# Graph tensor-product message passing with residual and layer normalization

A Trainium2 kernel in raw Bass, and a series of changes to it. Each change is traced through the code, then its result is given.

The kernel pads 400000 edges to 784 batches of 512 and runs them in 196 iterations of four. The Pool queue gathers node rows, the tensor engine computes the edge weights, the scalar engine applies the rectifier, scales the rows and builds one-hot windows, and the vector engine forms the messages. The tensor engine multiplies the messages by the one-hot windows into PSUM, and the vector engine adds each 64-node window into `acc`; a flag, `general`, selects a slower per-edge path when a batch does not fit its window. Ten node steps then fold `acc` with the self-interaction in PSUM, add the residual and normalize each row. Every order between engines comes from explicit semaphores and waits, and so do most orders between dependent instructions of one engine; the slow path's adds use `dve.drain()`.

## The reference

~~~python
import numpy as np
import jax
import jax.numpy as jnp
def _softmax(x, axis=-1):
    return jax.nn.softmax(x, axis=axis)
def _gelu(x):
    return jax.nn.gelu(x, approximate=True)
def _silu(x):
    return jax.nn.silu(x)
def _sigmoid(x):
    return jax.nn.sigmoid(x)
def _layernorm(x, axis=-1, eps=1e-05):
    m = jnp.mean(x, axis=axis, keepdims=True)
    v = jnp.var(x, axis=axis, keepdims=True)
    return (x - m) / jnp.sqrt(v + eps)
def _scatter_add(tgt, idx, src, axis=0):
    return tgt.at[idx].add(src)
def _segment_sum(src, seg, n):
    return jax.ops.segment_sum(src, seg, n)
kernel_name = 'mk_gnn_resnorm_d1_gnn_r8_656762'
def setup_inputs(seed: int=0):
    np.random.seed(seed)
    _w = jnp.asarray
    def _rec_inputs():
        import jax
        import jax.numpy as jnp
        _gk = jax.random.key(seed)
        x = -0.0005121 + 1.001 * jax.random.normal(jax.random.fold_in(_gk, 1), (12500, 32), jnp.float32)
        src = jax.random.randint(jax.random.fold_in(_gk, 2), (400000,), 0, 12500, jnp.int32)
        dst = jnp.minimum((12500 * jax.random.uniform(jax.random.fold_in(_gk, 3), (400000,)) ** 2.0).astype(jnp.int32), 99999)
        _o = jnp.argsort(dst, stable=True)
        src = src[_o]
        dst = dst[_o]
        edge_attr_32 = 0.000216709 + 1.00012 * jax.random.normal(jax.random.fold_in(_gk, 11), (400000, 32), jnp.float32)
        edge_attr_4 = 0.000714719 + 1.00021 * jax.random.normal(jax.random.fold_in(_gk, 12), (400000, 4), jnp.float32)
        return (x, src, dst, edge_attr_32, edge_attr_4)
    x, src, dst, edge_attr_32, edge_attr_4 = _rec_inputs()
    def _L0_gnn_setup():
        import jax, jax.numpy as jnp
        import numpy as np
        MUL = 8
        N_NODES = 12500
        N_EDGES = 100000
        EDGE_DIM = 32
        MLP_DIM = 64
        W_NUMEL = 4 * MUL * MUL
        ALPHA = 0.25
        C110 = 1.0 / np.sqrt(3.0)
        SI_SCALE = 1.0 / np.sqrt(MUL)
        key = jax.random.key(seed)
        ks = jax.random.split(key, 10)
        node_attr = jax.random.normal(ks[0], (N_NODES, 4 * MUL), dtype=jnp.float32)
        edge_index = jax.random.randint(ks[1], (2, N_EDGES), 0, N_NODES, dtype=jnp.int64)
        edge_sh = jax.random.normal(ks[2], (N_EDGES, 4), dtype=jnp.float32)
        edge_feat = jax.random.normal(ks[3], (N_EDGES, EDGE_DIM), dtype=jnp.float32)
        W1 = jax.random.normal(ks[4], (EDGE_DIM, MLP_DIM), dtype=jnp.float32) / np.sqrt(EDGE_DIM)
        b1 = jnp.zeros((MLP_DIM,), dtype=jnp.float32)
        W2 = jax.random.normal(ks[5], (MLP_DIM, W_NUMEL), dtype=jnp.float32) / np.sqrt(MLP_DIM)
        b2 = jnp.zeros((W_NUMEL,), dtype=jnp.float32)
        si_w0 = jax.random.normal(ks[6], (MUL, MUL), dtype=jnp.float32)
        si_w1 = jax.random.normal(ks[7], (MUL, MUL), dtype=jnp.float32)
        return {'node_attr': node_attr, 'edge_index': edge_index, 'edge_sh': edge_sh, 'edge_feat': edge_feat, 'W1': W1, 'b1': b1, 'W2': W2, 'b2': b2, 'si_w0': si_w0, 'si_w1': si_w1}
    _L0_gnn_all = _L0_gnn_setup()
    _L0_gnn_in = {k: v for k, v in _L0_gnn_all.items() if k in ('W1', 'b1', 'W2', 'b2', 'si_w0', 'si_w1')}
    del _L0_gnn_all
    return {'x': x, 'src': src, 'dst': dst, 'edge_attr_32': edge_attr_32, 'edge_attr_4': edge_attr_4, 'L0_gnn_W1': _L0_gnn_in['W1'], 'L0_gnn_b1': _L0_gnn_in['b1'], 'L0_gnn_W2': _L0_gnn_in['W2'], 'L0_gnn_b2': _L0_gnn_in['b2'], 'L0_gnn_si_w0': _L0_gnn_in['si_w0'], 'L0_gnn_si_w1': _L0_gnn_in['si_w1']}
def reference(x, src, dst, edge_attr_32, edge_attr_4, L0_gnn_W1, L0_gnn_b1, L0_gnn_W2, L0_gnn_b2, L0_gnn_si_w0, L0_gnn_si_w1):
    import jax
    import jax.numpy as jnp
    def _L0_gnn_ref(node_attr, edge_index, edge_sh, edge_feat, W1, b1, W2, b2, si_w0, si_w1):
        import jax, jax.numpy as jnp
        import numpy as np
        MUL = 8
        N_NODES = 12500
        N_EDGES = 100000
        EDGE_DIM = 32
        MLP_DIM = 64
        W_NUMEL = 4 * MUL * MUL
        ALPHA = 0.25
        C110 = 1.0 / np.sqrt(3.0)
        SI_SCALE = 1.0 / np.sqrt(MUL)
        n = node_attr.shape[0]
        e = edge_sh.shape[0]
        h = jax.nn.relu(edge_feat @ W1 + b1)
        w = (h @ W2 + b2).reshape(e, 4, MUL, MUL)
        w_000, w_011, w_101, w_110 = (w[:, 0], w[:, 1], w[:, 2], w[:, 3])
        s = node_attr[:, :MUL]
        v = node_attr[:, MUL:].reshape(n, MUL, 3)
        src, dst = (edge_index[0], edge_index[1])
        s_e = s[src]
        v_e = v[src]
        sh0 = edge_sh[:, 0]
        sh1 = edge_sh[:, 1:4]
        m0 = ALPHA * (jnp.einsum('ei,eio->eo', s_e * sh0[:, None], w_000) + C110 * jnp.einsum('eim,em,eio->eo', v_e, sh1, w_110))
        m1 = ALPHA * (jnp.einsum('ei,em,eio->eom', s_e, sh1, w_011) + jnp.einsum('eim,eio->eom', v_e * sh0[:, None, None], w_101))
        out0 = jax.ops.segment_sum(m0, dst, num_segments=n)
        out1 = jax.ops.segment_sum(m1.reshape(e, MUL * 3), dst, num_segments=n).reshape(n, MUL, 3)
        out0 = out0 + SI_SCALE * (s @ si_w0)
        out1 = out1 + SI_SCALE * jnp.einsum('nim,io->nom', v, si_w1)
        return jnp.concatenate([out0, out1.reshape(n, MUL * 3)], axis=-1)
    edge_index = jnp.stack([src, dst])
    x = _layernorm(x + _L0_gnn_ref(x, edge_index, edge_attr_4, edge_attr_32, L0_gnn_W1, L0_gnn_b1, L0_gnn_W2, L0_gnn_b2, L0_gnn_si_w0, L0_gnn_si_w1), axis=-1)
    return x
_drawn_inputs = setup_inputs
def setup_inputs(seed=0):
    import zlib
    import numpy as np
    out = dict(_drawn_inputs(seed))
    spreads = {'L0_gnn_b1': (0.0, 0.1), 'L0_gnn_b2': (0.0, 0.1)}
    factors = {}
    for name, (base, spread) in spreads.items():
        noise = np.random.default_rng([zlib.crc32(name.encode()), seed]).standard_normal(out[name].shape)
        drawn = base * np.exp(spread * noise) if base else spread * noise
        out[name] = jnp.asarray(drawn.astype(out[name].dtype))
    for name, factor in factors.items():
        out[name] = (out[name] * factor).astype(out[name].dtype)
    return out
~~~

## The kernel

This version passes the check below.

~~~python
from contextlib import ExitStack
import concourse.bass as bass
from concourse import mybir
P = 128
F32 = mybir.dt.float32
I32 = mybir.dt.int32
ALU = mybir.AluOpType
ACT = mybir.ActivationFunctionType
AX_X = mybir.AxisListType.X
MUL = 8
TILES = 4
BATCH = TILES * P
UNROLL = 4
LOAD = 2
WINDOW = 64
HALF = MUL // 2 * MUL
NODE_J = 10
NODE_STEP = NODE_J * P
ALPHA = 0.25
EPS = 1e-5
W101, W000, W110, W011, W_ALL = 0, 64, 128, 192, 256
S_COL, ROW = 3 * MUL, 4 * MUL
B_COL = ROW
T_COL = 5 * HALF
MSG = T_COL + 3 * MUL
CHUNK_B = MSG - P
C_EYE, C_IOTA, C_FOLD_A, C_FOLD_B, C_ALL = 0, 128, 192, 224, 256
def at_least(eng, sem, value):
    if not isinstance(value, int) or value > 0:
        eng.wait_ge(sem, value)
def build(nc, x_rows, x_nodes, x_cols, src, dst, dst_first, dst_rows, feat, sh, w1, b1, w2, b2,
          self_in_w, consts, out):
    n_nodes = out.shape[0]
    n_batches = dst_first.shape[1]
    n_iters = n_batches // UNROLL
    n_steps = x_nodes.shape[0] // NODE_STEP
    nodes_pad = n_steps * NODE_STEP
    assert n_batches % UNROLL == 0 and n_iters >= 3 and n_steps >= 2
    assert nodes_pad >= n_nodes + WINDOW
    last_rows = n_nodes - (n_steps - 1) * NODE_STEP
    assert last_rows % NODE_J == 0
    with ExitStack() as ctx:
        def sb(name, shape, dt=F32):
            return ctx.enter_context(nc.sbuf_tensor(name, shape, dt))
        def psum(name, shape):
            return ctx.enter_context(nc.psum_tensor(name, shape, F32))
        def sem(name):
            return ctx.enter_context(nc.semaphore(name))
        cst = sb("cst", [P, C_ALL])
        w1_sb = sb("w1_sb", [32, 64])
        b1_sb = sb("b1_sb", [64, 1])
        w2_sb = sb("w2_sb", [65, W_ALL])
        self_w = sb("self_w", [32, 32])
        self_ws = sb("self_ws", [32, 32])
        zero_row = sb("zero_row", [P, 1])
        one_col = sb("one_col", [P, 1])
        eps_col = sb("eps_col", [P, 1])
        dst_sb = sb("dst_sb", [P, n_batches * TILES], I32)
        first_sb = sb("first_sb", [P, n_batches], I32)
        neg_local = sb("neg_local", [P, n_batches * TILES])
        span = sb("span", [P, 4])
        worst = sb("worst", [1, 2])
        general = sb("general", [1, 1], I32)
        src_slot = [sb(f"src_slot{s}", [P, LOAD * TILES], I32) for s in range(2)]
        feat_slot = [sb(f"feat_slot{s}", [32, LOAD * BATCH]) for s in range(2)]
        sh_slot = [sb(f"sh_slot{s}", [P, LOAD, TILES, 4]) for s in range(2)]
        rows = sb("rows", [P, UNROLL, TILES, ROW])
        hidden = [sb(f"hidden{s}", [65, BATCH]) for s in range(2)]
        inputs = [sb(f"inputs{s}", [P, TILES, ROW + MUL]) for s in range(2)]
        v_sh1 = sb("v_sh1", [P, TILES, 3, MUL])
        prod = sb("prod", [P, TILES, 5, MUL * MUL])
        prod_s = sb("prod_s", [P, TILES, MUL, MUL])
        sum_s = sb("sum_s", [P, TILES, MUL])
        msg = [sb(f"msg{s}", [P, TILES, MSG]) for s in range(2)]
        dist = sb("dist", [P, TILES, WINDOW])
        onehot = [sb(f"onehot{s}", [P, TILES, WINDOW]) for s in range(2)]
        acc = sb("acc", [P, 2, nodes_pad])
        stage = [sb(f"stage{s}", [P, 2, NODE_J, P]) for s in range(2)]
        xc_sb = [sb(f"xc_sb{s}", [32, NODE_STEP]) for s in range(2)]
        xn_sb = [sb(f"xn_sb{s}", [P, NODE_J, ROW]) for s in range(2)]
        res = sb("res", [P, NODE_J, ROW])
        cen = sb("cen", [P, NODE_J, ROW])
        sqr = sb("sqr", [P, NODE_J, ROW])
        mean = sb("mean", [P, 2, NODE_J])
        std = sb("std", [P, 3, NODE_J])
        y_sb = [sb(f"y_sb{s}", [P, NODE_J, ROW]) for s in range(2)]
        hid_ps = [psum(f"hid_ps{s}", [64, BATCH]) for s in range(2)]
        w_ps = [psum(f"w_ps{s}", [P, TILES, W_ALL]) for s in range(2)]
        win_ps = psum("win_ps", [P, 2, 512])
        consts_in = sem("consts_in")
        dst_in = sem("dst_in")
        self_in = sem("self_in")
        src_in = [sem(f"src_in{s}") for s in range(2)]
        feat_in = [sem(f"feat_in{s}") for s in range(2)]
        sh_in = [sem(f"sh_in{s}") for s in range(2)]
        gathered = [sem(f"gathered{u}") for u in range(UNROLL)]
        zeroed = sem("zeroed")
        acc_zeroed = sem("acc_zeroed")
        checked = sem("checked")
        flag_ready = sem("flag_ready")
        viol_ready = sem("viol_ready")
        viol_row = sem("viol_row")
        hid_ready = sem("hid_ready")
        relu_done = sem("relu_done")
        w_ready = sem("w_ready")
        scaled = sem("scaled")
        dist_done = sem("dist_done")
        onehot_ready = sem("onehot_ready")
        v_sh1_done = sem("v_sh1_done")
        prod_v_done = sem("prod_v_done")
        b_done = sem("b_done")
        prod_s_done = sem("prod_s_done")
        prods_done = sem("prods_done")
        sum_s_done = sem("sum_s_done")
        halves_done = sem("halves_done")
        msg_ready = sem("msg_ready")
        scattered = sem("scattered")
        acc_done = sem("acc_done")
        added = sem("added")
        staged = sem("staged")
        nodes_in = [sem(f"nodes_in{s}") for s in range(2)]
        folded = sem("folded")
        norm = sem("norm")
        squared = sem("squared")
        rooted = sem("rooted")
        y_ready = sem("y_ready")
        y_out = [sem(f"y_out{s}") for s in range(2)]
        block = ctx.enter_context(nc.Block())
        def eye(n):
            return cst[:, C_EYE:C_EYE + n]
        iota = cst[:, C_IOTA:C_IOTA + WINDOW]
        def iterations(eng, step):
            step(0, True, False)
            with eng.Fori(1, n_iters - 1) as i:
                step(i, False, False)
            step(n_iters - 1, False, True)
        def node_steps(eng, step):
            with eng.Fori(0, n_steps - 3, 2) as k:
                step(k, 0, False)
                step(k + 1, 1, False)
            step(n_steps - 2, 0, False)
            step(n_steps - 1, 1, True)
        @block.sync
        def _(sp):
            def load_src(k, s):
                w = LOAD * TILES
                sp.dma_start(src_slot[s][:, :], src[:, bass.ds(k * w, w)]).then_inc(src_in[s], 16)
            def load_edges(k, s):
                w = LOAD * BATCH
                sp.dma_start(feat_slot[s][:, :], feat[:, bass.ds(k * w, w)]).then_inc(feat_in[s], 16)
                w = LOAD * TILES * 4
                sp.dma_start(sh_slot[s][:, :, :, :].rearrange("p b t c -> p (b t c)"),
                             sh[:, bass.ds(k * w, w)]).then_inc(sh_in[s], 16)
            load_src(0, 0)
            load_src(1, 1)
            sp.dma_start(dst_sb[:, :], dst).then_inc(dst_in, 16)
            sp.dma_start(first_sb[:, :], dst_first.broadcast_to([P, n_batches])).then_inc(dst_in, 16)
            for to, what in ((cst[:, :], consts), (w1_sb[:, :], w1), (b1_sb[:, :], b1),
                             (w2_sb[0:64, :], w2), (w2_sb[64:65, :], b2)):
                sp.dma_start(to, what).then_inc(consts_in, 16)
            load_edges(0, 0)
            sp.dma_start(self_w[:, :], self_in_w).then_inc(self_in, 16)
            def free_edges(n):
                at_least(sp, hid_ready, n)
                at_least(sp, msg_ready, n)
            def step(i):
                sp.wait_ge(gathered[0], 64 * i + 64)
                sp.wait_ge(gathered[1], 64 * i + 64)
                load_src(2 * i + 2, 0)
                free_edges(4 * i)
                load_edges(2 * i + 1, 1)
                sp.wait_ge(gathered[2], 64 * i + 64)
                sp.wait_ge(gathered[3], 64 * i + 64)
                load_src(2 * i + 3, 1)
                free_edges(4 * i + 2)
                load_edges(2 * i + 2, 0)
            step(0)
            with sp.Fori(1, n_iters - 1) as i:
                step(i)
            free_edges(n_batches - 4)
            load_edges(2 * n_iters - 1, 1)
            def nodes(k, s, last):
                if isinstance(k, int) and k < 2:
                    pass
                elif True:
                    sp.wait_ge(norm, 4 * k - 4)
                    sp.wait_ge(folded, k - 1)
                sp.dma_start(xc_sb[s][:, :], x_cols[:, bass.ds(k * NODE_STEP, NODE_STEP)]).then_inc(nodes_in[s], 16)
                sp.dma_start(xn_sb[s][:, :, :].rearrange("p j c -> p (j c)"),
                             x_nodes[bass.ds(k * NODE_STEP, NODE_STEP), :].rearrange("(p j) c -> p (j c)", p=P)
                             ).then_inc(nodes_in[s], 16)
            def results(k, s, last):
                sp.wait_ge(y_ready, k + 1)
                n = last_rows if last else NODE_STEP
                sp.dma_start(out[bass.ds(k * NODE_STEP, n), :].rearrange("(p j) c -> p (j c)", j=NODE_J),
                             y_sb[s][0:n // NODE_J, :, :].rearrange("p j c -> p (j c)")).then_inc(y_out[s], 16)
            nodes(0, 0, False)
            nodes(1, 1, False)
            with sp.Fori(0, n_steps - 3, 2) as k:
                results(k, 0, False)
                nodes(k + 2, 0, False)
                results(k + 1, 1, False)
                nodes(k + 3, 1, False)
            results(n_steps - 2, 0, False)
            results(n_steps - 1, 1, True)
            sp.wait_ge(y_out[0], 16 * (n_steps // 2))
            sp.wait_ge(y_out[1], 16 * (n_steps // 2))
        @block.gpsimd
        def _(pool):
            def step(i, first, last):
                for u in range(UNROLL):
                    if u % LOAD == 0:
                        pool.wait_ge(src_in[u // LOAD], 16 * i + 16)
                    at_least(pool, scaled, 4 * i + u - 3)
                    at_least(pool, prods_done, 4 * i + u - 3)
                    for t in range(TILES):
                        at = (u % LOAD) * TILES + t
                        pool.indirect_dma_start(
                            out=rows[:, u, t, :], out_offset=None, in_=x_rows,
                            in_offset=bass.IndirectOffsetOnAxis(ap=src_slot[u // LOAD][:, at:at + 1], axis=0),
                        ).then_inc(gathered[u], 16)
            iterations(pool, step)
        @block.tensor
        def _(pe):
            def hidden_layer(i, u):
                i, u = i + u // UNROLL, u % UNROLL
                slot = u // LOAD
                pe.wait_ge(feat_in[slot], 16 * i + 16)
                at_least(pe, relu_done, 4 * i + u - 1)
                at = (u % LOAD) * BATCH
                pe.matmul(hid_ps[u % 2][:, :], w1_sb[:, :], feat_slot[slot][:, at:at + BATCH],
                          start=True, stop=True).then_inc(hid_ready, 1)
            def edge_weights(i, u):
                i, u = i + u // UNROLL, u % UNROLL
                pe.wait_ge(relu_done, 4 * i + u + 1)
                at_least(pe, prods_done, 4 * i + u - 1)
                for t in range(TILES):
                    mm = pe.matmul(w_ps[u % 2][:, t, :], hidden[u % 2][:, t * P:(t + 1) * P],
                                   w2_sb[:, :], start=True, stop=True)
                mm.then_inc(w_ready, 1)
            def scatter(i, u, slow):
                m, hot = msg[u % 2], onehot[u % 2]
                pe.wait_ge(msg_ready, 4 * i + u + 1)
                if slow:
                    at_least(pe, acc_done, 4 * i + u)
                    for t in range(TILES):
                        to = win_ps[:, t // 2, (t % 2) * 256:(t % 2) * 256 + 256]
                        pe.matmul(to[:, 0:P], m[:, t, 0:P], eye(P), start=True, stop=True)
                        mm = pe.matmul(to[0:CHUNK_B, P:2 * P], m[:, t, P:MSG], eye(P), start=True, stop=True)
                    mm.then_inc(scattered, 1)
                    return
                pe.wait_ge(onehot_ready, 4 * i + u + 1)
                at_least(pe, acc_done, 4 * i + u - 1)
                for t in range(TILES):
                    pe.matmul(win_ps[:, u % 2, 0:WINDOW], m[:, t, 0:P], hot[:, t, :],
                              start=(t == 0), stop=(t == TILES - 1))
                for t in range(TILES):
                    mm = pe.matmul(win_ps[0:CHUNK_B, u % 2, WINDOW:2 * WINDOW], m[:, t, P:MSG], hot[:, t, :],
                                   start=(t == 0), stop=(t == TILES - 1))
                mm.then_inc(scattered, 1)
            def edges(slow):
                pe.wait_ge(consts_in, 16 * 5)
                pe.wait_ge(zeroed, 3)
                hidden_layer(0, 0)
                edge_weights(0, 0)
                hidden_layer(0, 1)
                def step(i, first, last):
                    for u in range(UNROLL):
                        if not last or u + 1 < UNROLL:
                            edge_weights(i, u + 1)
                        if not last or u + 2 < UNROLL:
                            hidden_layer(i, u + 2)
                        scatter(i, u, slow)
                iterations(pe, step)
            pe.wait_ge(consts_in, 16 * 5)
            pe.wait_ge(viol_ready, 1)
            pe.matmul(win_ps[0:1, 0, 0:P], span[:, 3:4], eye(P), start=True, stop=True).then_inc(viol_row, 1)
            pe.wait_ge(flag_ready, 1)
            flag = pe.value_load(general[0:1, 0:1], min_val=0, max_val=1)
            with pe.If(flag == 0):
                edges(False)
            with pe.Else():
                edges(True)
            def fold(k, s, last):
                pe.wait_ge(staged, k + 1)
                pe.wait_ge(nodes_in[s], 16 * (k - s) + 32)
                if not (isinstance(k, int) and k < 2):
                    pe.wait_ge(norm, 4 * k - 7)
                for j in range(NODE_J):
                    to = hid_fold[s][:, j, :]
                    pe.matmul(to, stage[s][:, 0, j, :], cst[:, C_FOLD_A:C_FOLD_A + ROW], start=True, stop=False)
                    pe.matmul(to, stage[s][0:CHUNK_B, 1, j, :], cst[0:CHUNK_B, C_FOLD_B:C_FOLD_B + ROW],
                              start=False, stop=False)
                    mm = pe.matmul(to, xc_sb[s][:, j:NODE_STEP:NODE_J], self_ws[:, :], start=False, stop=True)
                mm.then_inc(folded, 1)
            hid_fold = [w_ps[s][:, 0:2, :].rearrange("p t c -> p (t c)")[:, 0:NODE_J * ROW]
                        .rearrange("p (j c) -> p j c", c=ROW) for s in range(2)]
            pe.wait_ge(checked, 6)
            fold(0, 0, False)
            fold(1, 1, False)
            with pe.Fori(2, n_steps - 1, 2) as k:
                fold(k, 0, False)
                fold(k + 1, 1, False)
        @block.scalar
        def _(act):
            act.wait_ge(zeroed, 1)
            act.activation(acc[:, 1, :], zero_row[:, 0:1].broadcast_to([P, nodes_pad]), ACT.Copy).then_inc(acc_zeroed, 1)
            def relu(i, u):
                i, u = i + u // UNROLL, u % UNROLL
                act.wait_ge(hid_ready, 4 * i + u + 1)
                at_least(act, w_ready, 4 * i + u - 1)
                act.activation(hidden[u % 2][0:64, :], hid_ps[u % 2][:, :], ACT.Relu,
                               bias=b1_sb[:, 0:1]).then_inc(relu_done, 1)
            def scale_rows(i, u):
                i, u = i + u // UNROLL, u % UNROLL
                act.wait_ge(gathered[u], 64 * i + 64)
                if u % LOAD == 0:
                    act.wait_ge(sh_in[u // LOAD], 16 * i + 16)
                at_least(act, prods_done, 4 * i + u - 1)
                for t in range(TILES):
                    op = act.activation(inputs[u % 2][:, t, 0:ROW], rows[:, u, t, :], ACT.Copy,
                                        scale=sh_slot[u // LOAD][:, u % LOAD, t, 0:1])
                op.then_inc(scaled, 1)
            def distances(i, u):
                at_least(act, onehot_ready, 4 * i + u)
                for t in range(TILES):
                    op = act.activation(dist[:, t, :], iota, ACT.Abs,
                                        bias=neg_local[:, bass.ds((4 * i + u) * TILES + t, 1)])
                op.then_inc(dist_done, 1)
            def one_hot(i, u):
                act.wait_ge(dist_done, 4 * i + u + 1)
                at_least(act, scattered, 4 * i + u - 1)
                act.activation(onehot[u % 2][:, :, :], dist[:, :, :], ACT.Relu,
                               bias=one_col[:, 0:1], scale=-1.0).then_inc(onehot_ready, 1)
            def edges(slow):
                act.wait_ge(consts_in, 16 * 5)
                relu(0, 0)
                scale_rows(0, 0)
                def step(i, first, last):
                    for u in range(UNROLL):
                        more = not last or u + 1 < UNROLL
                        if more:
                            relu(i, u + 1)
                        if not slow:
                            distances(i, u)
                        if more:
                            scale_rows(i, u + 1)
                        if not slow:
                            one_hot(i, u)
                iterations(act, step)
            act.wait_ge(flag_ready, 1)
            flag = act.value_load(general[0:1, 0:1], min_val=0, max_val=1)
            with act.If(flag == 0):
                edges(False)
            with act.Else():
                edges(True)
            def stage_nodes(k, s, last):
                if not (isinstance(k, int) and k < 2):
                    act.wait_ge(folded, k - 1)
                act.activation(stage[s][:, :, :, :],
                               acc[:, :, bass.ds(k * NODE_STEP, NODE_STEP)].rearrange("p c (n j) -> p c j n", j=NODE_J),
                               ACT.Copy).then_inc(staged, 1)
            def layer_norm(k, s, last):
                act.wait_ge(norm, 4 * k + 3)
                act.activation(sqr[:, :, :], cen[:, :, :], ACT.Square).then_inc(squared, 1)
                act.wait_ge(norm, 4 * k + 4)
                act.activation(std[:, 1, :], std[:, 0, :], ACT.Sqrt, bias=eps_col[:, 0:1],
                               scale=1.0 / ROW).then_inc(rooted, 1)
            act.wait_ge(acc_done, n_batches)
            stage_nodes(0, 0, False)
            stage_nodes(1, 1, False)
            with act.Fori(0, n_steps - 3, 2) as k:
                layer_norm(k, 0, False)
                stage_nodes(k + 2, 0, False)
                layer_norm(k + 1, 1, False)
                stage_nodes(k + 3, 1, False)
            layer_norm(n_steps - 2, 0, False)
            layer_norm(n_steps - 1, 1, True)
        @block.vector
        def _(dve):
            dve.memset(zero_row[:, :], 0.0).then_inc(zeroed, 1)
            for s in range(2):
                dve.memset(hidden[s][64:65, :], 1.0).then_inc(zeroed, 1)
            dve.memset(one_col[:, :], 1.0).then_inc(zeroed, 1)
            dve.memset(eps_col[:, :], EPS).then_inc(zeroed, 1)
            dve.memset(acc[:, 0, :], 0.0).then_inc(zeroed, 1)
            for b in range(2):
                dve.memset(win_ps[:, b, :], 0.0).then_inc(zeroed, 1)
            dve.wait_ge(dst_in, 32)
            dve.tensor_tensor(neg_local[:, :].rearrange("p (b t) -> p b t", t=TILES),
                              first_sb[:, :].unsqueeze(2).broadcast_to([P, n_batches, TILES]),
                              dst_sb[:, :].rearrange("p (b t) -> p b t", t=TILES),
                              ALU.subtract).then_inc(checked, 1)
            dve.wait_ge(checked, 1)
            dve.tensor_reduce(span[:, 0:1], neg_local[:, :], AX_X, ALU.max).then_inc(checked, 1)
            dve.tensor_reduce(span[:, 1:2], neg_local[:, :], AX_X, ALU.min).then_inc(checked, 1)
            dve.wait_ge(checked, 3)
            dve.tensor_scalar(span[:, 2:3], span[:, 1:2], -1.0, float(1 - WINDOW), ALU.mult, ALU.add).then_inc(checked, 1)
            dve.wait_ge(checked, 4)
            dve.wait_ge(zeroed, 8)
            dve.tensor_tensor(span[:, 3:4], span[:, 0:1], span[:, 2:3], ALU.max).then_inc(viol_ready, 1)
            dve.wait_ge(viol_row, 1)
            dve.tensor_reduce(worst[:, 0:1], win_ps[0:1, 0, 0:P], AX_X, ALU.max).then_inc(checked, 1)
            dve.wait_ge(checked, 5)
            dve.tensor_scalar(general[:, :], worst[:, 0:1], 0.0, None, ALU.is_gt).then_inc(flag_ready, 1)
            dve.wait_ge(self_in, 16)
            dve.tensor_scalar(self_ws[:, :], self_w[:, :], float(MUL) ** -0.5, None, ALU.mult).then_inc(checked, 1)
            def messages(i, u):
                g = 4 * i + u
                shv = sh_slot[u // LOAD][:, u % LOAD, :, :]
                r, y, w, m = rows[:, u, :, :], inputs[u % 2], w_ps[u % 2], msg[u % 2]
                at_least(dve, msg_ready, g)
                dve.wait_ge(gathered[u], 64 * i + 64)
                if u % LOAD == 0:
                    dve.wait_ge(sh_in[u // LOAD], 16 * i + 16)
                dve.tensor_tensor(v_sh1[:, :, :, :], r[:, :, 0:S_COL].rearrange("p t (m i) -> p t m i", m=3),
                                  shv[:, :, 1:4].unsqueeze(3).broadcast_to([P, TILES, 3, MUL]),
                                  ALU.mult).then_inc(v_sh1_done, 1)
                dve.wait_ge(w_ready, g + 1)
                dve.tensor_tensor(prod_s[:, :, :, :],
                                  w[:, :, W011:W_ALL].rearrange("p t (i o) -> p t i o", o=MUL),
                                  r[:, :, S_COL:ROW].unsqueeze(3).broadcast_to([P, TILES, MUL, MUL]),
                                  ALU.mult).then_inc(prod_s_done, 1)
                dve.wait_ge(v_sh1_done, g + 1)
                dve.tensor_reduce(y[:, :, B_COL:B_COL + MUL], v_sh1[:, :, :, :].rearrange("p t m i -> p t i m"),
                                  AX_X, ALU.add).then_inc(b_done, 1)
                dve.wait_ge(scaled, g + 1)
                dve.tensor_tensor(
                    prod[:, :, 0:3, :].rearrange("p t m (i o) -> p t m i o", o=MUL),
                    w[:, :, W101:W000].rearrange("p t (i o) -> p t i o", o=MUL).unsqueeze(2)
                    .broadcast_to([P, TILES, 3, MUL, MUL]),
                    y[:, :, 0:S_COL].rearrange("p t (m i) -> p t m i", m=3).unsqueeze(4)
                    .broadcast_to([P, TILES, 3, MUL, MUL]), ALU.mult).then_inc(prod_v_done, 1)
                dve.wait_ge(b_done, g + 1)
                dve.tensor_tensor(
                    prod[:, :, 3:5, :].rearrange("p t b (i o) -> p t (b i) o", o=MUL),
                    w[:, :, W000:W011].rearrange("p t (i o) -> p t i o", o=MUL),
                    y[:, :, S_COL:ROW + MUL].unsqueeze(3).broadcast_to([P, TILES, 2 * MUL, MUL]),
                    ALU.mult).then_inc(prods_done, 1)
                dve.wait_ge(prod_s_done, g + 1)
                dve.tensor_reduce(sum_s[:, :, :], prod_s[:, :, :, :].rearrange("p t i o -> p t o i"),
                                  AX_X, ALU.add).then_inc(sum_s_done, 1)
                dve.wait_ge(prod_v_done, g + 1)
                dve.wait_ge(prods_done, g + 1)
                at_least(dve, scattered, g - 1)
                dve.tensor_tensor(m[:, :, 0:T_COL].rearrange("p t (b c) -> p t b c", c=HALF),
                                  prod[:, :, :, 0:HALF], prod[:, :, :, HALF:2 * HALF],
                                  ALU.add).then_inc(halves_done, 1)
                dve.wait_ge(sum_s_done, g + 1)
                dve.tensor_tensor(m[:, :, T_COL:MSG].rearrange("p t (m o) -> p t m o", m=3),
                                  sum_s[:, :, :].unsqueeze(2).broadcast_to([P, TILES, 3, MUL]),
                                  shv[:, :, 1:4].unsqueeze(3).broadcast_to([P, TILES, 3, MUL]),
                                  ALU.mult).then_inc(msg_ready, 1)
            def accumulate(i, u, slow):
                g = 4 * i + u
                if slow:
                    dve.wait_ge(scattered, g + 1)
                    for t in range(TILES):
                        col = (t % 2) * 256
                        with dve.Fori(0, P) as e:
                            node = dve.value_load(dst_rows[:, bass.ds(g * BATCH + t * P + e, 1)],
                                                  min_val=0, max_val=n_nodes - 1)
                            to = acc[:, :, bass.ds(node, 1)]
                            column = win_ps[:, t // 2, bass.ds(e + col, P + 1)][:, 0:P + 1:P].unsqueeze(2)
                            dve.tensor_tensor(to, to, column, ALU.add)
                            dve.drain()
                    dve.sem_inc(acc_done, 1)
                    return
                node = dve.value_load(first_sb[0:1, bass.ds(g, 1)], min_val=0, max_val=n_nodes - 1)
                dve.wait_ge(scattered, g + 1)
                to = acc[:, :, bass.ds(node, WINDOW)]
                dve.tensor_tensor(to, to, win_ps[:, u % 2, 0:2 * WINDOW].rearrange("p (c n) -> p c n", c=2),
                                  ALU.add).then_inc(acc_done, 1)
            def edges(slow):
                dve.wait_ge(acc_zeroed, 1)
                def step(i, first, last):
                    for u in range(UNROLL):
                        messages(i, u)
                        if not first or u > 0:
                            if not slow:
                                at_least(dve, acc_done, 4 * i + u - 1)
                            accumulate(i, u - 1, slow)
                iterations(dve, step)
                if not slow:
                    dve.wait_ge(acc_done, n_batches - 1)
                accumulate(n_iters - 1, UNROLL - 1, slow)
            dve.wait_ge(flag_ready, 1)
            flag = dve.value_load(general[0:1, 0:1], min_val=0, max_val=1)
            with dve.If(flag == 0):
                edges(False)
            with dve.Else():
                edges(True)
            def layer_norm(k, s, last):
                ps = w_ps[s][:, 0:2, :].rearrange("p t c -> p (t c)")[:, 0:NODE_J * ROW].rearrange("p (j c) -> p j c", c=ROW)
                dve.wait_ge(nodes_in[s], 16 * (k - s) + 32)
                dve.wait_ge(folded, k + 1)
                dve.tensor_tensor(res[:, :, :], ps, xn_sb[s][:, :, :], ALU.add).then_inc(norm, 1)
                dve.wait_ge(norm, 4 * k + 1)
                dve.tensor_reduce(mean[:, 0, :], res[:, :, :], AX_X, ALU.add).then_inc(norm, 1)
                dve.wait_ge(norm, 4 * k + 2)
                dve.scalar_tensor_tensor(out=cen[:, :, :], in0=mean[:, 0, :].unsqueeze(2).broadcast_to([P, NODE_J, ROW]),
                                         scalar=-1.0 / ROW, in1=res[:, :, :], op0=ALU.mult,
                                         op1=ALU.add).then_inc(norm, 1)
                dve.wait_ge(squared, k + 1)
                dve.tensor_reduce(std[:, 0, :], sqr[:, :, :], AX_X, ALU.add).then_inc(norm, 1)
                dve.wait_ge(rooted, k + 1)
                dve.reciprocal(std[:, 2, :], std[:, 1, :]).then_inc(checked, 1)
                dve.wait_ge(checked, k + 7)
                if not (isinstance(k, int) and k < 2):
                    dve.wait_ge(y_out[s], 8 * (k - s))
                dve.tensor_tensor(y_sb[s][:, :, :], cen[:, :, :],
                                  std[:, 2, :].unsqueeze(2).broadcast_to([P, NODE_J, ROW]),
                                  ALU.mult).then_inc(y_ready, 1)
            layer_norm(0, 0, False)
            layer_norm(1, 1, False)
            with dve.Fori(2, n_steps - 1, 2) as k:
                layer_norm(k, 0, False)
                layer_norm(k + 1, 1, False)
def constants():
    import numpy as np
    c = np.zeros((P, C_ALL), np.float32)
    c[:, C_EYE:C_EYE + P] = np.eye(P, dtype=np.float32)
    c[:, C_IOTA:C_IOTA + WINDOW] = np.arange(WINDOW, dtype=np.float32)
    c110 = 1.0 / np.sqrt(3.0)
    for o in range(MUL):
        for part in range(MUL // 2):
            for m in range(3):
                c[m * HALF + part * MUL + o, C_FOLD_A + MUL + 3 * o + m] = ALPHA
            c[3 * HALF + part * MUL + o, C_FOLD_A + o] = ALPHA
            c[part * MUL + o, C_FOLD_B + o] = ALPHA * c110
        for m in range(3):
            c[HALF + m * MUL + o, C_FOLD_B + MUL + 3 * o + m] = ALPHA
    return c
def layouts(x, src, dst, edge_attr_32, edge_attr_4, L0_gnn_W1, L0_gnn_b1, L0_gnn_W2, L0_gnn_b2,
            L0_gnn_si_w0, L0_gnn_si_w1):
    import numpy as np
    x, src, dst, feat, sh = (np.asarray(a) for a in (x, src, dst, edge_attr_32, edge_attr_4))
    n, e = x.shape[0], src.shape[0]
    per = BATCH * UNROLL
    pad = -e % per
    batches = (e + pad) // BATCH
    steps = -(-(n + WINDOW) // NODE_STEP)
    steps += steps % 2
    src = np.pad(src, (0, pad), mode="edge")
    dst = np.pad(dst, (0, pad), mode="edge")
    feat = np.pad(feat, ((0, pad), (0, 0)))
    sh = np.pad(sh, ((0, pad), (0, 0)))
    x_rows = np.concatenate([x[:, 8:].reshape(n, 8, 3).transpose(0, 2, 1).reshape(n, 24), x[:, :8]], axis=1)
    more = steps * NODE_STEP - n
    w2 = np.asarray(L0_gnn_W2).reshape(64, 4, 64)[:, [2, 0, 3, 1]].reshape(64, 256)
    b2 = np.asarray(L0_gnn_b2).reshape(1, 4, 64)[:, [2, 0, 3, 1]].reshape(1, 256)
    self_w = np.zeros((32, 32), x.dtype)
    self_w[24:, :8] = np.asarray(L0_gnn_si_w0)
    for m in range(3):
        self_w[8 * m:8 * m + 8, 8 + m::3] = np.asarray(L0_gnn_si_w1)
    return {
        "x_rows": x_rows,
        "x_nodes": np.pad(x, ((0, more), (0, 0))),
        "x_cols": np.pad(x_rows, ((0, more), (0, 0))).T,
        "src": src.reshape(batches * TILES, P).T,
        "dst": dst.reshape(batches * TILES, P).T,
        "dst_first": dst[::BATCH].reshape(1, batches),
        "dst_rows": dst.reshape(1, -1),
        "feat": feat.T,
        "sh": sh.reshape(batches * TILES, P, 4).transpose(1, 0, 2).reshape(P, -1),
        "w1": np.asarray(L0_gnn_W1),
        "b1": np.asarray(L0_gnn_b1).reshape(64, 1),
        "w2": w2,
        "b2": b2,
        "self_in_w": self_w,
        "consts": constants(),
    }
def kernel(**inputs):
    import numpy as np
    import concourse.bacc as bacc
    from concourse.bass_utils import run_bass_kernel_spmd
    nc = bacc.Bacc("TRN2", target_bir_lowering=False, num_devices=1)
    arrays = {k: np.ascontiguousarray(a) for k, a in layouts(**inputs).items()}
    args = {k: nc.dram_tensor(f"{k}_dram", a.shape, mybir.dt.from_np(a.dtype), kind="ExternalInput").ap()
            for k, a in arrays.items()}
    out = nc.dram_tensor("out_dram", inputs["x"].shape, F32, kind="ExternalOutput").ap()
    build(nc, out=out, **args)
    r = run_bass_kernel_spmd(nc, [{f"{k}_dram": a for k, a in arrays.items()}], core_ids=[0])
    return r.results[0]["out_dram"]
~~~

## The check

Each version is built for the chip and then run in the instruction-level simulator with its race detector on. The run must end, and the outputs must be finite and agree with the reference within bounds. A version can fail by a data race (a PSUM bank conflict among them), a semaphore race, a deadlock, NaN or inf, wrong values, a read of memory that it has not written, or a refusal by the build. The simulator fills memory that was never written with NaN and refuses most reads of bytes that still belong to an earlier tile.

## Change 1, to the kernel above

~~~diff
--- before.py
+++ after.py
@@ -322,7 +322,6 @@
                                         scale=sh_slot[u // LOAD][:, u % LOAD, t, 0:1])
                 op.then_inc(scaled, 1)
             def distances(i, u):
-                at_least(act, onehot_ready, 4 * i + u)
                 for t in range(TILES):
                     op = act.activation(dist[:, t, :], iota, ACT.Abs,
                                         bias=neg_local[:, bass.ds((4 * i + u) * TILES + t, 1)])
@@ -338,12 +337,10 @@
                 scale_rows(0, 0)
                 def step(i, first, last):
                     for u in range(UNROLL):
-                        more = not last or u + 1 < UNROLL
-                        if more:
-                            relu(i, u + 1)
                         if not slow:
                             distances(i, u)
-                        if more:
+                        if not last or u + 1 < UNROLL:
+                            relu(i, u + 1)
                             scale_rows(i, u + 1)
                         if not slow:
                             one_hot(i, u)
@@ -409,7 +406,6 @@
                 g = 4 * i + u
                 shv = sh_slot[u // LOAD][:, u % LOAD, :, :]
                 r, y, w, m = rows[:, u, :, :], inputs[u % 2], w_ps[u % 2], msg[u % 2]
-                at_least(dve, msg_ready, g)
                 dve.wait_ge(gathered[u], 64 * i + 64)
                 if u % LOAD == 0:
                     dve.wait_ge(sh_in[u // LOAD], 16 * i + 16)
@@ -484,7 +480,6 @@
                 if not slow:
                     dve.wait_ge(acc_done, n_batches - 1)
                 accumulate(n_iters - 1, UNROLL - 1, slow)
-            dve.wait_ge(flag_ready, 1)
             flag = dve.value_load(general[0:1, 0:1], min_val=0, max_val=1)
             with dve.If(flag == 0):
                 edges(False)
~~~

The change drops the `onehot_ready` wait in `distances`, the `msg_ready` wait in `messages` and the vector engine's `flag_ready` wait, and issues `relu` after `distances`. Two things are to be checked: whether `general` is fully written before the vector engine's `value_load` reads it, and whether every read of `dist`, `v_sh1`, `prod` and `sum_s` for one batch ends before the next batch overwrites them.

`general` has one writer, `dve.tensor_scalar(general[:, :], worst[:, 0:1], ...)`, which increments `flag_ready`. Behind it on the vector queue stand `dve.wait_ge(self_in, 16)`, the scaling into `self_ws` and the `value_load`. The last wait there on the engine's own work is `dve.wait_ge(checked, 5)`, and the fifth increment belongs to the reduction into `worst`, one instruction before the write. `self_in` counts only a transfer. The Trainium skill ("VectorE: DVE Perf Modes") reports that a same-engine read after write is treated as needing a semaphore. None is left here, so the `value_load` races with the write of `general`.

For the message buffers, `b_done` covers the read of `v_sh1` inside its own batch, and the next batch's `v_sh1_done` wait precedes its writes of `prod` and `sum_s`. `dist` is a second fault: `one_hot` for batch 0 reads it and `distances` for batch 1 follows with no wait between. That write lies a whole batch inside `edges`, behind the scalar engine's `flag_ready` wait, while the `value_load` stands before the branch, so `general` should be met first.

Verdict: it fails with a data race.

Result: the version failed with a data race.

~~~text
RaceCondition: Single-core race (core 0)
READ(general) without proper synchronization with prior op WRITE(general) which is DVE instruction #15, but this READ is only synchronized with DVE instructions through #14.
Prior Instruction I-1686 : DVE TensorScalarPtr wait:S[checked]>=5 out=[dt.int32@general_set:[[1, 1], [1, 1]]] in=[dt.float32@worst_set:[[2, 1], [1, 1]], 0] op0=AluOpType.is_gt reverse0=False op1=AluOpType.bypass reverse1=False apply_transpose=False is_tensor_scalar_addr=False is_scalar_tensor_tensor=False is_tensor_tensor_scan=False negate_second_output=False  update:S[flag_ready]++1
Current Instruction I-1690 : DVE TensorLoad out=[R[DVE_tmp_load_general_1689]] in=[dt.int32@general_set:[[1, 1], [1, 1]]] 
~~~

## Change 2, to the kernel above

~~~diff
--- before.py
+++ after.py
@@ -259,8 +259,8 @@
                                    start=(t == 0), stop=(t == TILES - 1))
                 mm.then_inc(scattered, 1)
             def edges(slow):
-                pe.wait_ge(consts_in, 16 * 5)
-                pe.wait_ge(zeroed, 3)
+                pe.wait_ge(consts_in, 16 * 4)
+                pe.wait_ge(zeroed, 5)
                 hidden_layer(0, 0)
                 edge_weights(0, 0)
                 hidden_layer(0, 1)
@@ -272,7 +272,7 @@
                             hidden_layer(i, u + 2)
                         scatter(i, u, slow)
                 iterations(pe, step)
-            pe.wait_ge(consts_in, 16 * 5)
+            pe.wait_ge(consts_in, 16 * 4)
             pe.wait_ge(viol_ready, 1)
             pe.matmul(win_ps[0:1, 0, 0:P], span[:, 3:4], eye(P), start=True, stop=True).then_inc(viol_row, 1)
             pe.wait_ge(flag_ready, 1)
~~~

The change lowers the tensor engine's two `consts_in` waits from five transfers' worth to four and raises its `zeroed` wait from 3 to 5. Two things are to be checked: whether `cst` and `w1_sb` have fully landed before the `eye(P)` matmul and `hidden_layer(0, 0)` read them, and whether all of `w2_sb`, its `b2` row included, has landed before `edge_weights(0, 0)` reads it.

Five transfers increment `consts_in` by 16 each: `cst`, `w1_sb`, `b1_sb`, the 64 rows of `w2` and the `b2` row, 80 in all. The `eye(P)` matmul reads `cst` behind a wait for 64, and `hidden_layer(0, 0)` reads `w1_sb` behind another wait for 64. `viol_ready` and `flag_ready` come from vector work that has no `consts_in` wait of its own, and `viol_row` brings only this same wait for 64. The Trainium skill ("DMA: Bandwidth & Descriptors") states that completion is not in issue order and that transfers sharing a semaphore can fill each other's counts. `w1_sb`, `b1_sb`, `w2` and `b2` alone make 4 x 16 = 64 while `cst` is still in flight. Several sets of transfers satisfy the same wait, so it does not say which data landed; this is a semaphore race at the tensor engine's `consts_in` wait.

`edge_weights(0, 0)` waits for `relu_done` to reach 1, and `relu(0, 0)` stands behind `act.wait_ge(consts_in, 16 * 5)`, so `w2_sb` with its last row is covered. The `zeroed` wait of 5 is reachable, since eight memsets increment it.

Verdict: it fails with a semaphore race.

Result: the version failed with a semaphore race.

~~~text
SemaphoreRace: PE (I-402) waits for semaphore $100 consts_in >= 64, which can be met by SP (I-56) (incremented it to 16), SP (I-57) (incremented it to 32), SP (I-58) (incremented it to 48), SP (I-59) (incremented it to 64) and also by SP (I-57) (incremented it to 32), SP (I-58) (incremented it to 48), SP (I-59) (incremented it to 64), SP (I-60) (incremented it to 80): on hardware the wait may pass after either.
~~~

## Change 3, to the kernel above

~~~diff
--- before.py
+++ after.py
@@ -322,7 +322,6 @@
                                         scale=sh_slot[u // LOAD][:, u % LOAD, t, 0:1])
                 op.then_inc(scaled, 1)
             def distances(i, u):
-                at_least(act, onehot_ready, 4 * i + u)
                 for t in range(TILES):
                     op = act.activation(dist[:, t, :], iota, ACT.Abs,
                                         bias=neg_local[:, bass.ds((4 * i + u) * TILES + t, 1)])
~~~

The change removes the wait on `onehot_ready` at the head of `distances`, so the scalar engine no longer waits there for the previous batch's `one_hot`. Two things are to be checked: whether `one_hot` has finished reading the single `dist` buffer before the next `distances` overwrites it, and whether the remaining `dist_done` wait still makes `one_hot` read its own batch's distances.

`dist` is a single buffer. Four activations of `distances` write it, and `one_hot` reads all of it and increments `onehot_ready`. From batch 0 the scalar queue runs `distances`, `scale_rows` for batch 1, `one_hot` for batch 0, `relu` for batch 2, then `distances` for batch 1. The only waits between that `one_hot` and the next `distances` are those of `relu`: `hid_ready` at 3 and `w_ready` at 1. They come from `hidden_layer(0, 2)` and `edge_weights(0, 0)`, both issued before `scatter(0, 0, slow)`, the first tensor work that needs `onehot_ready`. Neither shows that `one_hot` has finished. The Trainium skill ("ScalarE: Activation LUTs") gives an overlap between back-to-back ACTIVATEs, so a place in the queue does not end the earlier read. The write of `dist` for batch 1 races with the read by `one_hot` of batch 0.

`dist_done` rises once per batch, on the fourth activation, and `one_hot` waits for `4 * i + u + 1`. It therefore reads its own batch's distances, but that wait covers the writes before the read and nothing after it.

Verdict: it fails with a data race.

Result: the version failed with a data race.

~~~text
RaceCondition: Single-core race (core 0)
WRITE(dist) without proper synchronization with prior op READ(dist) which is Activation instruction #16, but this WRITE is only synchronized with Activation instructions through #11.
Prior Instruction I-1138 : ACT Activation wait:S[dist_done]>=1 out=[dt.float32@onehot0_set:[[256, 128], [1, 256]]] in=[dt.float32@dist_set:[[256, 128], [1, 256]], dt.float32@one_col_set:[[1, 128], [1, 1]], -1, 0] func=ActivationFunctionType.Relu  update:S[onehot_ready]++1
Current Instruction I-1142 : ACT Activation out=[dt.float32@dist_set:[[256, 128], [1, 64]]] in=[dt.float32@cst_set+128:[[256, 128], [1, 64]], dt.float32@neg_local_set+4:[[3136, 128], [1, 1]], 1, 0] func=ActivationFunctionType.Abs 
~~~

## Change 4, to the kernel above

~~~diff
--- before.py
+++ after.py
@@ -322,7 +322,6 @@
                                         scale=sh_slot[u // LOAD][:, u % LOAD, t, 0:1])
                 op.then_inc(scaled, 1)
             def distances(i, u):
-                at_least(act, onehot_ready, 4 * i + u)
                 for t in range(TILES):
                     op = act.activation(dist[:, t, :], iota, ACT.Abs,
                                         bias=neg_local[:, bass.ds((4 * i + u) * TILES + t, 1)])
@@ -338,12 +337,10 @@
                 scale_rows(0, 0)
                 def step(i, first, last):
                     for u in range(UNROLL):
-                        more = not last or u + 1 < UNROLL
-                        if more:
-                            relu(i, u + 1)
                         if not slow:
                             distances(i, u)
-                        if more:
+                        if not last or u + 1 < UNROLL:
+                            relu(i, u + 1)
                             scale_rows(i, u + 1)
                         if not slow:
                             one_hot(i, u)
@@ -409,7 +406,6 @@
                 g = 4 * i + u
                 shv = sh_slot[u // LOAD][:, u % LOAD, :, :]
                 r, y, w, m = rows[:, u, :, :], inputs[u % 2], w_ps[u % 2], msg[u % 2]
-                at_least(dve, msg_ready, g)
                 dve.wait_ge(gathered[u], 64 * i + 64)
                 if u % LOAD == 0:
                     dve.wait_ge(sh_in[u // LOAD], 16 * i + 16)
~~~

The change removes the `onehot_ready` wait in `distances` and the `msg_ready` wait in `messages`, and issues `relu` for the next batch after `distances`. Two things are to be checked: whether `one_hot` has finished reading `dist` before the next `distances` overwrites it, and whether each batch's reads of `v_sh1`, `prod_s`, `prod` and `sum_s` end before the next `messages` writes them.

In each pass of the loop in `step` the scalar queue now runs `distances` for this batch, `relu` and `scale_rows` for the next, then `one_hot`. The following pass opens with `distances`, so its first activation stands directly behind `one_hot` with no wait between them. `one_hot` for batch 0 reads the whole `dist` buffer; the next activation, tile 0 of batch 1, writes columns 0 to 63 of the same buffer. The newest wait on scalar work is `dist_done` at 1, met by the fourth activation of `distances` for batch 0, before the read. `onehot_ready` is the count that marks the end of that read, and the scalar engine no longer waits on it. Issue order does not end the read, so the write of `dist` is a data race.

The vector side is ordered. `messages` waits for its own `b_done` and `sum_s_done` before it ends, which closes the reads of `v_sh1` and `prod_s`. The next batch writes `prod` and `sum_s` only after its `v_sh1_done` wait, and that increment comes from an instruction queued behind the previous batch's last reads.

Verdict: it fails with a data race.

Result: the version failed with a data race.

~~~text
RaceCondition: Single-core race (core 0)
WRITE(dist) without proper synchronization with prior op READ(dist) which is Activation instruction #16, but this WRITE is only synchronized with Activation instructions through #10.
Prior Instruction I-1138 : ACT Activation wait:S[dist_done]>=1 out=[dt.float32@onehot0_set:[[256, 128], [1, 256]]] in=[dt.float32@dist_set:[[256, 128], [1, 256]], dt.float32@one_col_set:[[1, 128], [1, 1]], -1, 0] func=ActivationFunctionType.Relu  update:S[onehot_ready]++1
Current Instruction I-1139 : ACT Activation out=[dt.float32@dist_set:[[256, 128], [1, 64]]] in=[dt.float32@cst_set+128:[[256, 128], [1, 64]], dt.float32@neg_local_set+4:[[3136, 128], [1, 1]], 1, 0] func=ActivationFunctionType.Abs 
~~~

## Change 5, to the kernel above

~~~diff
--- before.py
+++ after.py
@@ -29,7 +29,7 @@
     if not isinstance(value, int) or value > 0:
         eng.wait_ge(sem, value)
 def build(nc, x_rows, x_nodes, x_cols, src, dst, dst_first, dst_rows, feat, sh, w1, b1, w2, b2,
-          self_in_w, consts, out):
+          si0, si1, consts, out):
     n_nodes = out.shape[0]
     n_batches = dst_first.shape[1]
     n_iters = n_batches // UNROLL
@@ -125,6 +125,7 @@
         rooted = sem("rooted")
         y_ready = sem("y_ready")
         y_out = [sem(f"y_out{s}") for s in range(2)]
+        feat_v = feat
         block = ctx.enter_context(nc.Block())
         def eye(n):
             return cst[:, C_EYE:C_EYE + n]
@@ -135,7 +136,7 @@
                 step(i, False, False)
             step(n_iters - 1, False, True)
         def node_steps(eng, step):
-            with eng.Fori(0, n_steps - 3, 2) as k:
+            with eng.Fori(0, n_steps - 2, 2) as k:
                 step(k, 0, False)
                 step(k + 1, 1, False)
             step(n_steps - 2, 0, False)
@@ -147,19 +148,23 @@
                 sp.dma_start(src_slot[s][:, :], src[:, bass.ds(k * w, w)]).then_inc(src_in[s], 16)
             def load_edges(k, s):
                 w = LOAD * BATCH
-                sp.dma_start(feat_slot[s][:, :], feat[:, bass.ds(k * w, w)]).then_inc(feat_in[s], 16)
+                sp.dma_start(feat_slot[s][:, :], feat_v[:, bass.ds(k * w, w)]).then_inc(feat_in[s], 16)
                 w = LOAD * TILES * 4
                 sp.dma_start(sh_slot[s][:, :, :, :].rearrange("p b t c -> p (b t c)"),
                              sh[:, bass.ds(k * w, w)]).then_inc(sh_in[s], 16)
             load_src(0, 0)
             load_src(1, 1)
             sp.dma_start(dst_sb[:, :], dst).then_inc(dst_in, 16)
-            sp.dma_start(first_sb[:, :], dst_first.broadcast_to([P, n_batches])).then_inc(dst_in, 16)
+            sp.dma_start(first_sb[:, :], dst_first.partition_broadcast(P) if False else
+                         dst_first.broadcast_to([P, n_batches])).then_inc(dst_in, 16)
             for to, what in ((cst[:, :], consts), (w1_sb[:, :], w1), (b1_sb[:, :], b1),
                              (w2_sb[0:64, :], w2), (w2_sb[64:65, :], b2)):
                 sp.dma_start(to, what).then_inc(consts_in, 16)
             load_edges(0, 0)
-            sp.dma_start(self_w[:, :], self_in_w).then_inc(self_in, 16)
+            sp.wait_ge(zeroed, 1)
+            for m in range(3):
+                sp.dma_start(self_w[m * MUL:(m + 1) * MUL, MUL + m:ROW:3], si1).then_inc(self_in, 16)
+            sp.dma_start(self_w[S_COL:ROW, 0:MUL], si0).then_inc(self_in, 16)
             def free_edges(n):
                 at_least(sp, hid_ready, n)
                 at_least(sp, msg_ready, n)
@@ -196,7 +201,7 @@
                              y_sb[s][0:n // NODE_J, :, :].rearrange("p j c -> p (j c)")).then_inc(y_out[s], 16)
             nodes(0, 0, False)
             nodes(1, 1, False)
-            with sp.Fori(0, n_steps - 3, 2) as k:
+            with sp.Fori(0, n_steps - 2, 2) as k:
                 results(k, 0, False)
                 nodes(k + 2, 0, False)
                 results(k + 1, 1, False)
@@ -260,7 +265,7 @@
                 mm.then_inc(scattered, 1)
             def edges(slow):
                 pe.wait_ge(consts_in, 16 * 5)
-                pe.wait_ge(zeroed, 3)
+                pe.wait_ge(zeroed, 4)
                 hidden_layer(0, 0)
                 edge_weights(0, 0)
                 hidden_layer(0, 1)
@@ -298,12 +303,12 @@
             pe.wait_ge(checked, 6)
             fold(0, 0, False)
             fold(1, 1, False)
-            with pe.Fori(2, n_steps - 1, 2) as k:
+            with pe.Fori(2, n_steps, 2) as k:
                 fold(k, 0, False)
                 fold(k + 1, 1, False)
         @block.scalar
         def _(act):
-            act.wait_ge(zeroed, 1)
+            act.wait_ge(zeroed, 2)
             act.activation(acc[:, 1, :], zero_row[:, 0:1].broadcast_to([P, nodes_pad]), ACT.Copy).then_inc(acc_zeroed, 1)
             def relu(i, u):
                 i, u = i + u // UNROLL, u % UNROLL
@@ -397,19 +402,18 @@
             dve.wait_ge(checked, 3)
             dve.tensor_scalar(span[:, 2:3], span[:, 1:2], -1.0, float(1 - WINDOW), ALU.mult, ALU.add).then_inc(checked, 1)
             dve.wait_ge(checked, 4)
-            dve.wait_ge(zeroed, 8)
+            dve.wait_ge(zeroed, 9)
             dve.tensor_tensor(span[:, 3:4], span[:, 0:1], span[:, 2:3], ALU.max).then_inc(viol_ready, 1)
             dve.wait_ge(viol_row, 1)
             dve.tensor_reduce(worst[:, 0:1], win_ps[0:1, 0, 0:P], AX_X, ALU.max).then_inc(checked, 1)
             dve.wait_ge(checked, 5)
             dve.tensor_scalar(general[:, :], worst[:, 0:1], 0.0, None, ALU.is_gt).then_inc(flag_ready, 1)
-            dve.wait_ge(self_in, 16)
+            dve.wait_ge(self_in, 64)
             dve.tensor_scalar(self_ws[:, :], self_w[:, :], float(MUL) ** -0.5, None, ALU.mult).then_inc(checked, 1)
             def messages(i, u):
                 g = 4 * i + u
                 shv = sh_slot[u // LOAD][:, u % LOAD, :, :]
                 r, y, w, m = rows[:, u, :, :], inputs[u % 2], w_ps[u % 2], msg[u % 2]
-                at_least(dve, msg_ready, g)
                 dve.wait_ge(gathered[u], 64 * i + 64)
                 if u % LOAD == 0:
                     dve.wait_ge(sh_in[u // LOAD], 16 * i + 16)
@@ -484,7 +488,6 @@
                 if not slow:
                     dve.wait_ge(acc_done, n_batches - 1)
                 accumulate(n_iters - 1, UNROLL - 1, slow)
-            dve.wait_ge(flag_ready, 1)
             flag = dve.value_load(general[0:1, 0:1], min_val=0, max_val=1)
             with dve.If(flag == 0):
                 edges(False)
@@ -513,7 +516,7 @@
                                   ALU.mult).then_inc(y_ready, 1)
             layer_norm(0, 0, False)
             layer_norm(1, 1, False)
-            with dve.Fori(2, n_steps - 1, 2) as k:
+            with dve.Fori(2, n_steps, 2) as k:
                 layer_norm(k, 0, False)
                 layer_norm(k + 1, 1, False)
 def constants():
@@ -549,10 +552,6 @@
     more = steps * NODE_STEP - n
     w2 = np.asarray(L0_gnn_W2).reshape(64, 4, 64)[:, [2, 0, 3, 1]].reshape(64, 256)
     b2 = np.asarray(L0_gnn_b2).reshape(1, 4, 64)[:, [2, 0, 3, 1]].reshape(1, 256)
-    self_w = np.zeros((32, 32), x.dtype)
-    self_w[24:, :8] = np.asarray(L0_gnn_si_w0)
-    for m in range(3):
-        self_w[8 * m:8 * m + 8, 8 + m::3] = np.asarray(L0_gnn_si_w1)
     return {
         "x_rows": x_rows,
         "x_nodes": np.pad(x, ((0, more), (0, 0))),
@@ -567,7 +566,8 @@
         "b1": np.asarray(L0_gnn_b1).reshape(64, 1),
         "w2": w2,
         "b2": b2,
-        "self_in_w": self_w,
+        "si0": np.asarray(L0_gnn_si_w0),
+        "si1": np.asarray(L0_gnn_si_w1),
         "consts": constants(),
     }
 def kernel(**inputs):
~~~

The change loads `self_w` on chip from `si0` and `si1` by four transfers, raises several `zeroed` waits, rewrites loop bounds, and drops the vector engine's `msg_ready` and `flag_ready` waits. Two things are to be checked: whether `zeroed` receives enough increments to reach the 9 that the vector engine waits for, and whether every element of `self_w` outside the four transfers is set to zero before `self_ws` is computed.

`zeroed` is incremented by eight memsets: `zero_row`, two `hidden` rows, `one_col`, `eps_col`, half of `acc` and two banks of `win_ps`. The diff adds none, so `dve.wait_ge(zeroed, 9)` could never pass, and `viol_ready` and `flag_ready` would never come.

`self_w` holds 32 x 32 = 1024 elements. Three transfers of 64 from `si1` and one of 64 from `si0` write 256, and the other 768 have no writer; `sp.wait_ge(zeroed, 1)` counts only `zero_row`. Both places are broken, and without the `flag_ready` wait the vector engine's read of `general` is unordered too. All three need a kernel that has been built.

The build stops earlier, at `self_w[m * MUL:(m + 1) * MUL, MUL + m:ROW:3]`. For `m = 0` the last dimension takes columns 8, 11, up to 29: eight elements at step 3, no two adjacent, so each of the 64 elements is a run of its own. The builder rejects a `dma_start` whose last dimension is not contiguous, and this call carries no exemption. The refusal falls while the sync block is being traced, before any wait can run.

Verdict: the build refuses it.

Result: the version was refused by the build.

~~~text
ValueError: Your last dimension for self_w ap.ap=[[32, 8], [3, 8]] isn't contiguous! This results in O(n) DMAs for 1 element each. Fix or silence with `dma_start(..., allow_slow_non_contiguous=True)` or `with nc.allow_non_contiguous_dma(reason=...)`, which add [1, 1] padding
  line 582, in kernel: build(nc, out=out, **args)
  line 144, in build: @block.sync
  line 166, in _: sp.dma_start(self_w[m * MUL:(m + 1) * MUL, MUL + m:ROW:3], si1).then_inc(self_in, 16)
~~~

## Change 6, to the kernel above

~~~diff
--- before.py
+++ after.py
@@ -467,6 +467,7 @@
                     dve.sem_inc(acc_done, 1)
                     return
                 node = dve.value_load(first_sb[0:1, bass.ds(g, 1)], min_val=0, max_val=n_nodes - 1)
+                at_least(dve, acc_done, g)
                 dve.wait_ge(scattered, g + 1)
                 to = acc[:, :, bass.ds(node, WINDOW)]
                 dve.tensor_tensor(to, to, win_ps[:, u % 2, 0:2 * WINDOW].rearrange("p (c n) -> p c n", c=2),
@@ -477,12 +478,8 @@
                     for u in range(UNROLL):
                         messages(i, u)
                         if not first or u > 0:
-                            if not slow:
-                                at_least(dve, acc_done, 4 * i + u - 1)
                             accumulate(i, u - 1, slow)
                 iterations(dve, step)
-                if not slow:
-                    dve.wait_ge(acc_done, n_batches - 1)
                 accumulate(n_iters - 1, UNROLL - 1, slow)
             dve.wait_ge(flag_ready, 1)
             flag = dve.value_load(general[0:1, 0:1], min_val=0, max_val=1)
~~~

The change moves the `acc_done` wait from the callers of `accumulate` into its fast path, after the `value_load` of `node` and before the `scattered` wait. Two things are to be checked: whether `at_least(dve, acc_done, g)` asks for every earlier update of `acc` at each call, the last included, and whether the `value_load` from `first_sb` depends on nothing that the moved wait ordered.

The fast path of `accumulate` increments `acc_done` once per batch, on its add into `acc`. Inside it `g = 4 * i + u`, and `step` calls it with `u - 1`, so the moved wait asks for `4 * i + u - 1` in the caller's terms, the value that the removed line asked for. For batch 0, `g` is the integer 0 and `at_least` emits nothing; no earlier add exists, and `acc_zeroed` and the `zeroed` wait of 8 cover the clearing. For batch g the wait requires g increments, so batches 0 to g - 1 are all added. The last call has `i = 195` and `u = 3`, so it waits for 783, which is `n_batches - 1`. The slow branch returns above the new line and keeps its own `dve.drain()`.

The `value_load` reads `first_sb`, whose only writer is a transfer counted by `dst_in`; `dve.wait_ge(dst_in, 32)` stands before the first use and nothing writes `first_sb` again. The load touches neither `acc` nor `win_ps`. Both the `acc_done` and the `scattered` waits still precede the add, so the read and update of `acc` stay ordered.

Verdict: it passes the check.

Result: the version passed the check.

## Change 7, to the kernel above

~~~diff
--- before.py
+++ after.py
@@ -260,7 +260,7 @@
                 mm.then_inc(scattered, 1)
             def edges(slow):
                 pe.wait_ge(consts_in, 16 * 5)
-                pe.wait_ge(zeroed, 3)
+                pe.wait_ge(zeroed, 4)
                 hidden_layer(0, 0)
                 edge_weights(0, 0)
                 hidden_layer(0, 1)
@@ -298,12 +298,12 @@
             pe.wait_ge(checked, 6)
             fold(0, 0, False)
             fold(1, 1, False)
-            with pe.Fori(2, n_steps - 1, 2) as k:
+            with pe.Fori(2, n_steps, 2) as k:
                 fold(k, 0, False)
                 fold(k + 1, 1, False)
         @block.scalar
         def _(act):
-            act.wait_ge(zeroed, 1)
+            act.wait_ge(zeroed, 2)
             act.activation(acc[:, 1, :], zero_row[:, 0:1].broadcast_to([P, nodes_pad]), ACT.Copy).then_inc(acc_zeroed, 1)
             def relu(i, u):
                 i, u = i + u // UNROLL, u % UNROLL
~~~

The change raises the `zeroed` waits to 4 on the tensor engine and 2 on the scalar engine, and ends the tensor engine's `fold` loop at `n_steps` instead of `n_steps - 1`. Two things are to be checked: whether the `fold` loop still runs exactly the steps that `staged` and `folded` count, and whether `zeroed` reaches the new values with `zero_row` and both `hidden` rows already written.

The 12500 nodes and a window of 64 need ten steps of 1280, and `steps += steps % 2` keeps the count even. The end of `Fori` is exclusive, as `iterations` shows by running `step(n_iters - 1, ...)` separately after its loop. From 2 by 2, an end of 9 gives k = 2, 4, 6, 8, and an end of 10 gives the same four. With `fold(0, ...)` and `fold(1, ...)` ahead, there are ten folds, 0 to 9. `stage_nodes` runs for 0 and 1 and then for k + 2 and k + 3 with k = 0, 2, 4, 6, so `staged` also reaches 10, and the vector engine's last `layer_norm` waits for `folded` at 10.

The vector engine increments `zeroed` in the order `zero_row`, two `hidden` rows, `one_col`, `eps_col`, `acc`, then two banks of `win_ps`: eight in all, with no wait among them. A count of 2 includes `zero_row`, which the scalar copy reads. A count of 4 includes both `hidden` rows, which `edge_weights` reads. The tensor engine's branch already stands behind `flag_ready`, which follows `dve.wait_ge(zeroed, 8)`, so the raised wait adds no cycle.

Verdict: it passes the check.

Result: the version passed the check.

## Change 8, to the kernel above

~~~diff
--- before.py
+++ after.py
@@ -338,12 +338,10 @@
                 scale_rows(0, 0)
                 def step(i, first, last):
                     for u in range(UNROLL):
-                        more = not last or u + 1 < UNROLL
-                        if more:
-                            relu(i, u + 1)
                         if not slow:
                             distances(i, u)
-                        if more:
+                        if not last or u + 1 < UNROLL:
+                            relu(i, u + 1)
                             scale_rows(i, u + 1)
                         if not slow:
                             one_hot(i, u)
@@ -409,7 +407,6 @@
                 g = 4 * i + u
                 shv = sh_slot[u // LOAD][:, u % LOAD, :, :]
                 r, y, w, m = rows[:, u, :, :], inputs[u % 2], w_ps[u % 2], msg[u % 2]
-                at_least(dve, msg_ready, g)
                 dve.wait_ge(gathered[u], 64 * i + 64)
                 if u % LOAD == 0:
                     dve.wait_ge(sh_in[u // LOAD], 16 * i + 16)
~~~

The change issues `relu` for the next batch after `distances` on the scalar engine and removes the `msg_ready` wait at the head of `messages`. Two things are to be checked: whether each batch's reads of `v_sh1`, `prod_s`, `prod` and `sum_s` end before the next `messages` writes them, and whether the later `relu` leaves no cycle among the waits on `onehot_ready`, `relu_done` and `scattered`.

In `messages` for batch g, the wait for `b_done` at g + 1 follows the reduction that reads `v_sh1`, and the wait for `sum_s_done` at g + 1 follows the one that reads `prod_s`. Both pass before batch g + 1 begins. `prod` and `sum_s` are read by the last two instructions, which increment `halves_done` and `msg_ready`. Batch g + 1 then issues its `v_sh1` multiply and waits for `v_sh1_done` at g + 2 before it writes `prod` or `sum_s`. That increment stands behind both reads in VectorE's strict FIFO, so every read has ended.

On the scalar queue, `relu` for batch g + 1 now follows `distances` for g, which needs `onehot_ready` at g from `one_hot` of g - 1, earlier on the same queue. That `one_hot` needs `scattered` at g - 2, so scatters up to g - 3. On the tensor queue those precede `edge_weights` for g + 1, the first work that waits for this `relu`. `relu` itself needs `hidden_layer` of g + 1, issued before `scatter` of g - 1, and `w_ready` at g. Every wait points to earlier work, so no circle closes.

Verdict: it passes the check.

Result: the version passed the check.
